# A change to a kernel

A Trainium2 kernel in raw Bass. Each change is traced through the code before it is run; then its result is given, and at the end why.

## The inputs

The reference program's inputs, by name, type and shape:

~~~text
x: float32 [625, 768]
src: int32 [10000]
dst: int32 [10000]
edge_type_34: int32 [10000]
edge_type_8: int32 [10000]
L0_gnn_W1: float32 [8, 768, 768]
L0_gnn_root1: float32 [768, 768]
L0_gnn_b1: float32 [768]
L0_gnn_W2: float32 [8, 768, 768]
L0_gnn_root2: float32 [768, 768]
L0_gnn_b2: float32 [768]
L1_gnn_W_rel: float32 [34, 768, 768]
L1_gnn_W_root: float32 [768, 768]
L1_gnn_b_rgcn: float32 [768]
L1_gnn_W_gcn: float32 [768, 768]
L1_gnn_b_gcn: float32 [768]
L2_gnn_W1: float32 [768, 768]
L2_gnn_a_src1: float32 [8, 96]
L2_gnn_a_dst1: float32 [8, 96]
L2_gnn_b1: float32 [768]
L2_gnn_W2: float32 [768, 768]
L2_gnn_a_src2: float32 [1, 768]
L2_gnn_a_dst2: float32 [1, 768]
L2_gnn_b2: float32 [768]
L3_gnn_W: float32 [64, 64]
L3_gnn_attn_l: float32 [1, 12, 64]
L3_gnn_attn_r: float32 [1, 12, 64]
L3_gnn_W_res: float32 [64, 64]
~~~

## The kernel

This version passes the check below. Parts that the changes do not touch are left out, as marked.

~~~python
from contextlib import ExitStack
import concourse.bass as bass
from concourse import mybir
ALU = mybir.AluOpType
ACT = mybir.ActivationFunctionType
AX = mybir.AxisListType
F32 = mybir.dt.float32
F32R = mybir.dt.float32r
F16 = mybir.dt.float16
I32 = mybir.dt.int32
P = 128
N, D, E = 625, 768, 10000
NG = -(-N // P)
NP = NG * P
# ... lines 15 to 17 left out
EP, EC = 125, 80
# ... lines 19 to 21 left out
H3, C3 = 12, 64
# ... lines 23 to 33 left out
def gnn_kernel(nc, a, out):
    ctx = ExitStack()
    with ctx:
# ... lines 37 to 55 left out
        alT = arena[0:H3, 7680:8320]
        rowZ = arena[:, 8320:9600].rearrange("p (b n) -> p b n", b=2)
        mx_scr = [arena[:, o:o + NP] for o in (7040, 9600, 10240)]
        hrow = arena[0:2 * NG, 10880:10880 + 2 * P].rearrange("p (b n) -> p b n", b=2)
# ... lines 60 to 66 left out
        RC = 10
# ... lines 68 to 131 left out
        oh_s = sb("oh_s", [P, 2, NP], F16)
# ... lines 133 to 142 left out
        ident = sb("ident", [P, P])
        iota = sb("iota", [P, P + 2])
        iota16 = sb("iota16", [P, NP + 1], F16)
# ... lines 146 to 153 left out
        al = sb("al", [P, 3, NG, H3])
        mxt = sb("mxt", [P, 2, NG])
        mz = sb("mz", [P, 2, NG])
        mcol = sb("mcol", [P, 2, 2, NG])
# ... lines 158 to 162 left out
        ps = ctx.enter_context(nc.psum_tensor("ps", [P, 8, 512], F32))
        psf = ps[:].rearrange("p b n -> p (b n)")
        U = nc.dram_tensor("U", [R1 * NP, D], F32, kind="Internal").ap()
        UMAIN = R1 * TO * P
        urow_d = nc.dram_tensor("urow_d", [R1 * NP, 1], F32, kind="Internal").ap()
        h_d = nc.dram_tensor("h_d", [NP, D], F32, kind="Internal").ap()
        kinv_d = nc.dram_tensor("kinv_d", [NP, R0 + R1], F32, kind="Internal").ap()
        rows_d = nc.dram_tensor("rows_d", [3, H3, NP], F32, kind="Internal").ap()
        terms_d = nc.dram_tensor("terms_d", [3, H3, 2, NP], F32, kind="Internal").ap()
        S = {n: sem(n) for n in (
            "x_in edges_in dve_nop w64_in consts vec_ok ln_var ln_std ln_h hT_tp hT_hi hT_lo "
            "w_hi w_lo steps evac pool_idx pool_nop msg_hi msg_lo agg_pe acc_out "
# ... lines 175 to 178 left out
            "elu_v elu_m elu_e bd_z bd_tp bd_ok ft_mm ft_ev chain out_st").split()}
# ... lines 180 to 184 left out
        v_st = [sem(f"v_st{j}") for j in range(2)]
        k_in = [sem("k_in0"), sem("k_in1")]
        g_in = [sem(f"g_in{b}") for b in range(GB)]
# ... lines 188 to 193 stand in the diff
        Q_GCN = Q_L1 + 2 * (R1 + 1)
        Q_G1, Q_G2 = Q_GCN + 2, Q_GCN + 4
        Q_END = Q_G2 + 2
# ... lines 197 to 205 left out
        def lists_at(k, j=None, i=None):
            if i is None:
                return [r for n in range(5) for r in lists_at(k, None, 5 * j + n)]
            return [R1 // 2 * k + r for r in sides_at(R1 // 2, i)]
        ZR = 288
        ZN = 2 * 2 * (R0 - 1)
        assert ZN * ZR >= UMAIN - R0 * NP
        def each_further(eng, n_ov, steps):
            with eng.Fori(0, NV // NVB) as b:
                with eng.If(b * NVB < n_ov):
                    with eng.Fori(0, NVB) as i:
                        with eng.If(b * NVB + i < n_ov):
                            steps(b * NVB + i)
        def sums(c0, g=None):
            if g is None:
                return ps[:, 0:NG, :] if c0 == 0 else psf[:, 512 * NG:512 * NG + 256 * NG].rearrange("p (g n) -> p g n", g=NG)
            return psf[:, ds(512 * g, 512)] if c0 == 0 else psf[:, ds(512 * NG + 256 * g, 256)]
        @block.sync
        def _(sp):
# ... lines 225 to 227 left out
            for k, name in enumerate(("src", "dst", "edge_type_8", "edge_type_34")):
                sp.dma_start(e_i[:, k, :], a[name].rearrange("(p c) -> p c", c=EC)).then_inc(S["edges_in"], 16)
            for k, name in enumerate(("L3_gnn_W", "L3_gnn_W_res")):
                for i in range(2):
                    sp.dma_start(w64[:, k, 64 * i:64 * i + 64], a[name]).then_inc(S["w64_in"], 16)
            def load(it, o, src):
                sp.wait_ge(S["w_lo"], o + 2 * it + 1)
                sp.dma_start(raw[:, o % 2], src).then_inc(w_in[o % 2], 16)
# ... lines 236 to 239 left out
            def store(it, o, r, hf):
                for g in range(NG):
                    sp.wait_ge(S["evac"], 5 * (o + 2 * it) + g + 3)
                    sp.dma_start(U[ds(r * NP + g * P, P), hf * HALF:(hf + 1) * HALF], ust[:, g, :]).then_inc(u_st[g], 16)
            def phase(Wr, root, o, nr, after):
                def pair(it):
                    for j in range(2):
                        load(it, o + 2 + j, rel(Wr, it + 1, j))
                        store(it, o + j, it, j)
                        f = 2 * it + j + (0 if o == Q_C1 else ZN // 2)
                        sp.dma_start(U[ds(f * ZR + R0 * NP, ZR), :].rearrange("r (c n) -> (r c) n", n=256).rearrange("(t p) n -> p t n", p=96),
                                     z16[0:96].bitcast(F32).unsqueeze(1).to_broadcast([96, ZR * D // 256 // 96, 256])
                                     ).then_inc(S["u_zero"], 16)
                lo = 0
                if o == Q_C1:
                    with sp.Fori(0, 5) as it:
                        pair(it)
# ... lines 257 to 259 left out
                if o == Q_C2:
# ... lines 261 to 263 left out
                    sp.dma_start(urow_d.rearrange("(r n) o -> r (n o)", n=NP), urow).then_inc(S["urow_st"], 16)
# ... lines 265 to 272 left out
            def vector(name, v):
                if v >= 2:
                    sp.wait_ge(S["vec_ok"], v - 1)
                src = a[name]
                if len(src.shape) == 2:
                    src = src.rearrange("h c -> (h c)")
                elif len(src.shape) == 3:
                    src = src.rearrange("o h c -> (o h c)")
                sp.dma_start(vec[:, v % 2, :], src.partition_broadcast(P)).then_inc(v_in[v % 2], 16)
# ... lines 282 to 322 left out
            def attention(n, v, bias):
                H, s = HEADS[n][0], A[n]
                sp.wait_ge(s["row_cp"], 1)
                sp.dma_start(rows_d[n, 0:H, :], alT[0:H, :]).then_inc(s["row_st"], 16)
# ... lines 327 to 331 left out
                def head(it, j, more):
                    hd = 2 * it + j
                    sp.wait_ge(s["row_cp"], hd + 2)
                    sp.dma_start(terms_d[n, ds(hd, 1)].rearrange("o k (g p) -> (o k g) p", p=P), hrow[:, j, :]).then_inc(s["row_st"], 16)
# ... lines 336 to 367 left out
        def _(pool):
            pool.memset(x[:, NG - 1, :], 0.0).then_inc(S["consts"], 1)
            pool.memset(ident[:], 0.0).then_inc(S["consts"], 1)
# ... lines 371 to 385 left out
            pool.iota(iota16[:], [[1, NP + 1]], base=0, channel_multiplier=0, allow_small_or_imprecise_dtypes=True).then_inc(S["consts"], 1)
            pool.iota(iota128[:], [[P, EC]], base=0, channel_multiplier=0, allow_small_or_imprecise_dtypes=True).then_inc(S["consts"], 1)
# ... lines 388 to 472 left out
            def q_tiles(n):
                H, s = HEADS[n][0], A[n]
# ... lines 475 to 491 left out
        def _(act):
            cp, rl = ACT.Copy, ACT.Relu
            def split(it, o):
                act.wait_ge(w_in[o % 2], 16 * (it + o // 2 + 1))
                act.wait_ge(S["steps"], 5 * (o + 2 * it) + 5)
                act.activation(w_hi[:, o % 2], raw[:, o % 2], cp).then_inc(S["w_hi"], 1)
            def evac(it, o, g, dst, stored):
                s = 5 * (o + 2 * it) + g
                act.wait_ge(S["steps"], s + 11)
                if stored is not None:
                    act.wait_ge(u_st[g], stored)
                act.activation(dst, ps[:, (o + g) % 2, 0:HALF] if len(dst.shape) == 2 else
                               ps[:, (o + g) % 2, 0:HALF].rearrange("p (h c) -> p h c", h=dst.shape[1]), cp).then_inc(S["evac"], 1)
# ... lines 505 to 507 left out
            def transpose(k, fn):
                for kt in range(KT):
                    act.wait_ge(S["hT_tp"], KT * k + kt + 1)
                    b = 2 * (kt % 2)
                    act.activation(hT_hi[:, kt, :], psf[:, 512 * b:512 * b + NP], fn).then_inc(S["hT_hi"], 1)
            def phase(o, nr, st):
                def pair(it, first=False):
                    for j in range(2):
                        split(it, o + j + 1)
                        for g in range(NG):
                            evac(it, o + j, g, ust[:, g, :], None if first and j == 0 else 16 * (st + 2 * it + j))
# ... lines 519 to 531 left out
            def relations(o, st):
# ... lines 533 to 538 left out
                def pair(it, last):
                    for rr in range(2):
                        for j in range(2):
                            end = last and rr == 1
                            if not (end and j == 1):
                                act.wait_ge(w_in[1 - j], 16 * (2 * it + rr + j + Q_REL // 2 + 1))
                                act.wait_ge(S["steps"], S_REL + 4 * TC * it + TC * (2 * rr + j) + 10)
                                act.activation(w_hi[:, 1 - j], raw[:, 1 - j], cp).then_inc(S["w_hi"], 1)
                            for g in range(TC):
                                k = TC * (2 * rr + j) + g
                                act.wait_ge(S["steps"], S_REL + 4 * TC * it + k + 11)
                                act.wait_ge(u_st[TC * j + g], 16 * (2 * it + rr + st))
                                act.activation(ust[:, TC * j + g, :], ps[:, g, 0:HALF], cp).then_inc(S["evac"], 1)
                                if TC * j + g < 3 and not end:
                                    hc_part(it + rr, 1 - rr, TC * j + g)
# ... lines 554 to 562 left out
            def further():
# ... lines 564 to 567 left out
                def tile(c):
                    r = act.value_load(ov[0:1, 0, ds(c, 1)], min_val=0, max_val=R1 - 1)
                    k = act.value_load(ov[0:1, 1, ds(c, 1)], min_val=0, max_val=TO - 1)
                    for j in range(2):
                        act.wait_ge(vw_in[j], 16 * c + 16)
                        act.activation(w_hi[:, j], raw[:, j], cp).then_inc(S["v_hi"], 1)
# ... lines 574 to 576 left out
                    for j in range(2):
                        act.wait_ge(S["v_mm"], 2 * c + j + 1)
                        act.wait_ge(v_st[j], 16 * c + 16)
                        act.activation(ust[:, j, :], ps[:, j, 0:HALF], cp).then_inc(S["v_ev"], 1)
# ... lines 581 to 584 left out
                split(0, Q_GCN)
            def messages(ph):
                with act.Fori(0, NT // GU) as it:
                    for o in range(GU):
# ... lines 589 to 591 left out
                        act.activation(msg_hi[:, o % MB, :], gat[:, o % GB, :], cp,
# ... lines 593 to 598 left out
            split(0, 0)
# ... lines 600 to 611 left out
            for s in range(NG):
                act.wait_ge(S["ct_tp"], s + 1)
                b = 4 + 2 * (s % 2)
                act.activation(CT[:, s, :], psf[:, 512 * b:512 * b + NP], cp).then_inc(S["ct_cp"], 1)
            act.wait_ge(S["deg_ok"], 1)
            act.activation(std[:], deg[:], ACT.Sqrt).then_inc(S["deg_sq"], 1)
            transpose(3, cp)
            def dense(q, dst):
                for k in range(2):
                    if q + k + 1 < Q_SPLIT[q]:
                        split(0, q + k + 1)
# ... lines 623 to 627 left out
            act.wait_ge(S["ln_c"], 1)
            act.activation(CT, CT, ACT.Ln).then_inc(S["ln_cc"], 1)
            dense(Q_G1, lambda g, k: R[:, g, 0:H2 * (C2 + 1)].rearrange("p (h c) -> p h c", c=C2 + 1)[:, 4 * k:4 * k + 4, 0:C2])
# ... lines 631 to 649 stand in the diff
                        act.wait_ge(s[f"rd{j % 2}"], 16 * (it + j // 2) + 16)
                    act.wait_ge(s["p_ok"], 10 * it + i + 6)
                    act.activation(zt[:, t, :], rowZ[:, j % 2, :], ACT.Identity,
                                   bias=al[:, 0, t, ds(2 * it + j, 1)]).then_inc(s["z_ok"], 1)
                def e(it, i):
# ... lines 655 to 657 left out
                    if t in ADD_DVE:
                        act.wait_ge(s["d_ok"], len(by_dve) * (2 * it + j) + by_dve.index(t) + 1)
                    else:
                        act.wait_ge(s["q_ok"], len(by_pool) * (2 * it + j) + by_pool.index(t) + 1)
                    if H > 1:
                        act.wait_ge(s["o_mm"], 10 * it + i + 1)
                    act.activation(out_tile(i % 2, i % NG), zt[:, i % NG, :], ACT.Exp).then_inc(s["p_ok"], 1)
                def heads(it, m, last):
                    for i in range(m):
# ... lines 667 to 669 left out
                        if i % NG == 3 and not last:
                            head_rows(n, it + 1, i // NG)
                for i in range(3):
                    z(0, i)
                if H == 1:
                    heads(0, NG, True)
                else:
                    with act.Fori(0, H // 2 - 1) as it:
# ... lines 678 to 683 stand in the diff
            split(0, Q_G2)
# ... lines 685 to 703 stand in the diff
            n_chain = [0]
            def link(ins):
# ... lines 706 to 722 left out
            def transpose(k, relu):
                for kt in range(KT):
                    dve.wait_ge(S["hT_hi"], KT * k + kt + 1)
                    b = 2 * (kt % 2)
                    src, hi = psf[:, 512 * b:512 * b + NP], hT_hi[:, kt, :].bitcast(F32)
                    if relu:
                        dve.scalar_tensor_tensor(hT_lo[:, kt, :], src, 0.0, hi, ALU.max, ALU.subtract).then_inc(S["hT_lo"], 1)
                    else:
                        dve.tensor_tensor(hT_lo[:, kt, :], src, hi, ALU.subtract).then_inc(S["hT_lo"], 1)
            def split(it, o):
                dve.wait_ge(S["w_hi"], o + 2 * it + 1)
                dve.tensor_tensor(w_lo[:, o % 2], raw[:, o % 2], w_hi[:, o % 2].bitcast(F32), ALU.subtract).then_inc(S["w_lo"], 1)
            def sort(between):
# ... lines 736 to 744 left out
                dve.tensor_copy(rs[:], pre[:, :, EC - 1]).then_inc(S["srt_rs"], 1)
# ... lines 746 to 764 left out
                link(dve.tensor_scalar(pos_i[:], pos[:], -1.0, None, ALU.add))
                link(dve.tensor_single_scalar(hi_i[:], pos_i[:], 7, ALU.arith_shift_right))
                link(dve.tensor_copy(hi_f[:], hi_i[:]))
# ... lines 768 to 775 stand in the diff
                        dve.wait_ge(S["srt_mm"], s - 1)
                    dve.tensor_tensor(oh_lo[0:EP, b], lo_f[:, c0:c0 + RC].unsqueeze(2).to_broadcast([EP, RC, P]),
                                      iota[0:EP, 1:P + 1].unsqueeze(1).to_broadcast([EP, RC, P]), ALU.is_equal)
                    link(dve.tensor_tensor(oh_hi[0:EP], hi_f[:, c0:c0 + RC].unsqueeze(2).to_broadcast([EP, RC, NT]),
                                           iota[0:EP, 0:NT].unsqueeze(1).to_broadcast([EP, RC, NT]), ALU.is_equal))
                    dve.tensor_tensor(val_hi[0:EP, b], oh_hi[0:EP].unsqueeze(2).to_broadcast([EP, RC, 4, NT]),
                                      vals[:, c0:c0 + RC, :].unsqueeze(3).to_broadcast([EP, RC, 4, NT]), ALU.mult).then_inc(S["srt_rhs"], 1)
                dve.wait_ge(S["srt_mm"], EC // RC)
# ... lines 784 to 786 left out
                for k in range(2):
                    ins = dve.scalar_tensor_tensor(ix_f[:, k, :], tab[:, 2 + k, :], float(NP), tab[:, 0, :], ALU.mult, ALU.add)
# ... lines 789 to 793 left out
                    ins = dve.tensor_scalar(grp_p[:, :, k], grp_f[:].rearrange("p (t k) -> p t k", k=GB)[:, :, k], float(8 ** k), None, ALU.mult)
                link(ins)
                link(dve.tensor_reduce(grp_f[:, 0:NT // GB], grp_p[:], AX.X, ALU.add))
# ... lines 797 to 805 stand in the diff
                ins.then_inc(S["cnt_oh"], 1)
            def counted():
# ... lines 808 to 818 left out
            def c_side(part):
                def side(it, stride, o):
# ... lines 821 to 825 left out
                    n = NP if part == 0 else CW
                    dve.tensor_scalar(oh_s[:, o % 2, 0:n], iota16[:, 1 + CW * part:1 + CW * part + n], tab[:, 0, ds(t, 1)],
                                      None, ALU.is_equal).then_inc(S["c_oh"], 1)
                return side
            def messages(ph):
                with dve.Fori(0, NT // GU) as it:
# ... lines 832 to 839 left out
            def sources():
                dve.wait_ge(S["c_pe"], NT + 2)
                dve.tensor_scalar(has[:, 0:512], ps[0:R1, 7, :], 1.0, None, ALU.min)
                link(dve.tensor_scalar(has[:, 512:NP], ps[0:R1, 2, CW:CW + NP - 512], 1.0, None, ALU.min))
                link(dve.tensor_tensor_scan(rank, has, has, 0.0, ALU.add, ALU.max))
                dve.tensor_tensor(key, rank, has, ALU.mult)
                link(dve.tensor_scalar(urow, rank, float(TC * P), ubase[0:R1, 1:2], ALU.is_gt, ALU.mult))
# ... lines 847 to 858 stand in the diff
                place, rel = ov_f[:, 2, 0:NV], ov_f[:, 3, 0:NV]
                link(dve.tensor_reduce(rel, ov_cmp, AX.X, ALU.add))
                link(dve.tensor_scalar(place, rel, float(R1), None, ALU.is_ge))
                link(dve.scalar_tensor_tensor(place, rel, 2.0 * R1, place, ALU.is_ge, ALU.add))
                link(dve.scalar_tensor_tensor(rel, place, -float(R1), rel, ALU.mult, ALU.add))
                dve.tensor_copy(ov[:, 0, 0:NV], rel)
                dve.tensor_copy(ov[:, 1, 0:NV], place)
                dve.tensor_copy(ov[:, 0, NV:NV + 1], ov_f[:, 1, TO * R1 - 1:TO * R1]).then_inc(S["ov_ok"], 1)
# ... lines 867 to 881 left out
            def relations(o, v, stride, side):
                split(0, o + 1)
                bias(o, v, 0)
                split(0, o + 2)
# ... lines 886 to 889 left out
                for t in range(LEAD):
                    side(0, stride, t)
                def pair(it, sides, last=False):
                    for rr in range(2):
                        for j in range(2):
                            end = last and rr == 1
                            if not (end and j == 1):
                                dve.wait_ge(S["w_hi"], Q_REL + 4 * it + 2 * rr + j + 2)
                                dve.tensor_tensor(w_lo[:, 1 - j], raw[:, 1 - j], w_hi[:, 1 - j].bitcast(F32), ALU.subtract).then_inc(S["w_lo"], 1)
                            for g in range(TC):
                                if TC * j + g < 3 and not end:
                                    hc_part(it + rr, 1 - rr, TC * j + g)
                                if sides:
                                    for t in sides_at(stride, TC * (2 * rr + j) + g, 4 * TC):
                                        if not (isinstance(it, int) and stride * it + t + LEAD >= NT):
                                            side(it, stride, t + LEAD)
                lo = (NT - LEAD) // stride
                with dve.Fori(0, lo) as it:
                    pair(it, True)
                pair(lo, True)
                with dve.Fori(lo + 1, R1 // 2 - 1) as it:
                    pair(it, False)
                pair(R1 // 2 - 1, False, True)
                counts_out(1)
            def further():
# ... lines 915 to 931 left out
                split(0, Q_GCN)
            def phase(o, nr, v, stride=0, side=None):
                def ahead(it, t):
                    if not (isinstance(it, int) and stride * it + t + LEAD >= NT):
                        side(it, stride, t + LEAD)
                def pair(it, sides):
                    for j in range(2):
                        split(it, o + j + 1)
                        if sides:
                            for i in range(5 * j, 5 * j + 5):
                                for t in sides_at(stride, i):
                                    ahead(it, t)
                lo = 0
                if side:
                    for t in range(LEAD):
                        side(0, stride, t)
                    lo = (NT - LEAD) // stride
                    with dve.Fori(0, lo) as it:
                        pair(it, True)
                    pair(lo, True)
                    lo += 1
# ... lines 953 to 963 stand in the diff
                    dve.tensor_copy(lidx[:], ps[:, 7, 0:TC * R1]).then_inc(S["l_ix"], 1)
# ... lines 965 to 973 stand in the diff
                    with dve.Fori(5, lo) as it:
                        for j in range(2):
                            split(it, o + j + 1)
# ... lines 977 to 980 left out
                    dve.wait_ge(S["w_done"], NT // GB + 2)
                if lo < nr:
# ... lines 983 to 988 stand in the diff
                dve.wait_ge(S["vec_ok"], v + 1)
            def counts_out(part):
                dve.wait_ge(S["c_pe"], NT * (part + 1) + 2)
                dve.tensor_copy(C[:, :, CW * part:CW * (part + 1)], ps[:, 2:2 + NG, 0:CW]).then_inc(S["acc_out"], 1)
            def sums_out(ph, into_x):
                dve.wait_ge(S["agg_pe"], NT * (ph + 1) + MB)
                for c0, c1 in ((0, 512), (512, D)):
                    ins = dve.tensor_tensor((R if into_x else h)[:, :, c0:c1], R[:, :, c0:c1], sums(c0), ALU.add)
                if into_x:
                    link(ins)
                    ins = dve.tensor_tensor(x[:], x[:], R[:, :, 0:D], ALU.add)
# ... lines 1000 to 1008 left out
            split(0, 0)
# ... lines 1010 to 1043 left out
            for k in range(2):
                if Q_GCN + k + 1 < Q_SPLIT[Q_GCN]:
                    split(0, Q_GCN + k + 1)
            dve.wait_ge(v_in[1], 32)
            dve.tensor_tensor(x[:], x[:], vec[:, 1, :].unsqueeze(1).to_broadcast([P, NG, D]), ALU.add).then_inc(S["vec_ok"], 1)
            dve.wait_ge(S["vec_ok"], 4)
            dve.wait_ge(S["evac"], 5 * (Q_GCN + 2) + 2)
            for g in range(NG):
                dve.tensor_scalar(R[:, g, 0:D], R[:, g, 0:D], dinv[:, g:g + 1], None, ALU.mult).then_inc(S["gcn_y"], 1)
# ... lines 1053 to 1065 left out
            dve.tensor_tensor(CT, CT, h[:, :, 0:NP], ALU.add).then_inc(S["ct_ln"], 1)
            def heads_of(n, g):
                H, c = HEADS[n]
                return R[:, g, 0:H * (c + 1)].rearrange("p (h c) -> p h c", c=c + 1) if H > 1 else R[:, g, 0:c].unsqueeze(1)
            def scores(n, v, parts):
                H, c = HEADS[n]
                for k in range(2):
                    dve.wait_ge(v_in[(v + k) % 2], 16 * ((v + k) // 2 + 1))
                for g, h0, h1, done, value in parts:
                    dve.wait_ge(done, value)
                    t = [arena[:, 2560 + 1280 * k:2560 + 1280 * k + (h1 - h0) * c].rearrange("p (h c) -> p h c", c=c) for k in range(2)]
                    for k in range(2):
                        ins = dve.tensor_tensor(t[k], heads_of(n, g)[:, h0:h1, 0:c],
                                                vec[:, (v + k) % 2, h0 * c:h1 * c].rearrange("p (h c) -> p h c", c=c), ALU.mult)
                    link(ins)
                    for k in range(2):
                        ins = dve.tensor_reduce(al[:, k, g, h0:h1], t[k], AX.X, ALU.add)
                    link(ins)
                dve.sem_inc(A[n]["al_ok"], 1)
                dve.sem_inc(S["vec_ok"], 2)
                link(dve.tensor_scalar(al[:, 2, :, 0:H], al[:, 0, :, 0:H], 0.2, None, ALU.mult))
            def maximum(n, it, j, groups):
# ... lines 1088 to 1102 left out
                if NG - 1 in groups:
# ... lines 1104 to 1107 left out
                    if not first:
                        dve.wait_ge(s["row_tp"], hd)
# ... lines 1110 to 1112 left out
                    dve.tensor_tensor(mcol[:, j, 0, :].unsqueeze(2), d, m, ALU.subtract).then_inc(s["mx_ok"], 1)
# ... lines 1114 to 1127 left out
            def head_out(n, it, j, put, steps):
                H, c = HEADS[n]
# ... lines 1130 to 1139 left out
            def all_heads(n, put, steps):
                H = HEADS[n][0]
                def pair(it, first, last):
                    for i in range(2 * NG):
                        leaky(n, it, i)
                        if i % NG < 3 and not last:
                            maximum(n, it + 1, i // NG, ((0, 1), (2, 3), (4,))[i % NG])
                        if i == 3 and not first:
                            head_out(n, it - 1, 1, put, steps)
                        if i == NG + 3:
                            head_out(n, it, 0, put, steps)
                for j in range(2):
                    maximum(n, 0, j, range(NG))
                pair(0, True, False)
                with dve.Fori(1, H // 2 - 1) as it:
                    pair(it, False, False)
                pair(H // 2 - 1, False, True)
                head_out(n, H // 2 - 1, 1, put, steps)
# ... lines 1158 to 1161 left out
            scores(0, 4, [(g, H2 // 2 * k, H2 // 2 * (k + 1), S["evac"], 5 * (Q_G1 + k) + g + 3) for k in range(2) for g in range(NG)])
# ... lines 1163 to 1165 left out
            link(dve.tensor_tensor(h[:], h[:], vec[:, 0, :].unsqueeze(1).to_broadcast([P, NG, D]), ALU.add))
            dve.sem_inc(S["vec_ok"], 1)
            dve.tensor_scalar(R[:, :, 0:D], h[:], 0.0, None, ALU.min).then_inc(S["elu_m"], 1)
# ... lines 1169 to 1171 left out
            dve.scalar_tensor_tensor(h[:], R[:, :, 0:D], -1.0, h[:], ALU.add, ALU.add).then_inc(S["elu_v"], 1)
            dve.wait_ge(S["elu_v"], 1)
            dve.memset(R[:, :, D:D + 1], 1.0).then_inc(S["bd_ok"], 1)
            split(0, Q_G2)
            transpose(5, False)
            split(0, Q_G2 + 1)
            dve.wait_ge(S["w_lo"], Q_G2 + 4)
            scores(1, 7, [(g, 0, 1, S["evac"], 5 * (Q_G2 + 1) + g + 3) for g in range(NG)])
# ... lines 1180 to 1183 left out
            link(dve.tensor_tensor(x[:], x[:], vec[:, 1, :].unsqueeze(1).to_broadcast([P, NG, D]), ALU.add))
# ... lines 1185 to 1192 left out
                    ins = dve.scalar_tensor_tensor(x[:, g, cols], ps[:, b + k, 0:HALF], rz[:, 0, g:g + 1], x[:, g, cols], ALU.mult, ALU.add)
                ins.then_inc(A[1]["o_ev"], 1)
            dve.wait_ge(A[1]["o_ev"], NG)
# ... lines 1196 to 1203 stand in the diff
                dve.tensor_tensor(t, o, r, ALU.mult).then_inc(s["o_r"], 1)
                dve.wait_ge(s["o_r"], base + 3)
                dve.tensor_tensor(t, t, h[:, :, cols], ALU.add).then_inc(s["o_r"], 1)
# ... lines 1207 to 1212 left out
        def _(pe):
            def transpose(k):
                for kt in range(KT):
                    b = 2 * (kt % 2)
                    if kt >= 2:
                        pe.wait_ge(S["hT_lo"], KT * k + kt - 1)
                    for g in range(NG):
                        ins = pe.transpose(psf[:, 512 * b + P * g:512 * b + P * (g + 1)], h[:, g, P * kt:P * (kt + 1)], ident[:])
                    ins.then_inc(S["hT_tp"], 1)
            def step(it, o, g):
                s = 5 * (o + 2 * it) + g
                if g == 0:
                    pe.wait_ge(S["w_lo"], o + 2 * it + 3)
                pe.wait_ge(S["evac"], s + 1)
                acc = ps[:, (o + g) % 2, 0:HALF]
                product(acc, (hT_hi, hT_lo), o % 2, slice(P * g, P * (g + 1))).then_inc(S["steps"], 1)
# ... lines 1229 to 1242 left out
            def c_side(part):
                def side(it, stride, o):
# ... lines 1245 to 1248 left out
                    if part == 0:
                        pe.matmul(ps[0:R1, 7, :], oh_rr[:, b, :], oh_s[:, b, 0:512], start=False, stop=True, skip_group_check=True)
                        pe.matmul(ps[0:R1, 2, CW:CW + NP - 512], oh_rr[:, b, :], oh_s[:, b, 512:NP], start=False, stop=True, skip_group_check=True)
                    pe.matmul(bank(g, CW), oh_d[:, b, :], oh_s[:, b, 0:CW], start=False, stop=True, skip_group_check=True).then_inc(S["c_pe"], 1)
                return side
            def messages(ph, q, i):
                pe.wait_ge(S["evac"], 5 * q + 2)
                clear(i, range(8))
                with pe.Fori(0, NT // GU) as it:
                    for o in range(GU):
# ... lines 1259 to 1261 left out
                        for part in (msg_hi, msg_lo):
                            for c0, c1 in ((0, 512), (512, D)):
# ... lines 1264 to 1266 left out
            def sort(beside):
                for s in range(EC // RC):
                    pe.wait_ge(S["srt_rhs"], s + 1)
                    for c in range(RC):
                        ins = pe.matmul(ps[:, 5, 0:4 * NT], oh_lo[0:EP, s % 2, c, :], val_hi[0:EP, s % 2, c].rearrange("p v n -> p (v n)"),
                                        start=(s + c == 0), stop=(s * RC + c == EC - 1))
                    ins.then_inc(S["srt_mm"], 1)
                    beside(s)
# ... lines 1275 to 1279 left out
            def phase(o, nr, stride=0, side=None):
                def pair(it, sides):
                    for j in range(2):
                        for g in range(NG):
                            step(it, o + j, g)
                            if sides:
                                for t in sides_at(stride, 5 * j + g):
                                    if not (isinstance(it, int) and stride * it + t >= NT):
                                        side(it, stride, t)
                lo = 0
                if side:
                    lo = NT // stride
                    with pe.Fori(0, lo) as it:
                        pair(it, True)
                    pair(lo, True)
                    pair(lo + 1, False)
                    lo += 2
                    keys()
                    for it in range(lo, nr):
                        for i in range(2 * NG):
                            step(it, o + i // NG, i % NG)
                            for r in lists_at(it - lo, None, i):
                                node_list(r, r % 2)
# ... lines 1303 to 1312 stand in the diff
                    with pe.Fori(0, 2) as it:
                        for i in range(2 * NG):
                            step(it, o + 6 + i // NG, i % NG)
# ... lines 1316 to 1319 left out
                if lo < nr:
                    with pe.Fori(lo, nr) as it:
                        pair(it, False)
                for j in range(2):
                    for g in range(NG):
                        step(0, o + 2 * nr + j, g)
            def keys():
                pe.wait_ge(S["key_ok"], 1)
                pe.wait_ge(S["acc_out"], 2)
                for g in range(NG):
                    pe.transpose(ps[:, 3, R1 * g:R1 * (g + 1)], key[:, P * g:P * (g + 1)], ident[0:R1, 0:R1])
                pe.transpose(ps[0:1, 3, R1 * NG:R1 * (NG + 1)], rank[:, NP - 1:NP], ident[0:R1, 0:R1]).then_inc(S["key_tp"], 1)
                pe.matmul(ps[:, 7, :], z16[:, 0:P], z16[:], start=True, stop=True)
# ... lines 1333 to 1339 left out
            def product(acc, part, j, kt_rows):
                n = 0
                for kt in range(KT):
                    hi, lo = (t[:, kt, kt_rows] for t in part)
                    for l, r in ((hi, w_hi), (hi, w_lo), (lo, w_hi)):
                        ins = pe.matmul(acc, l, r[:, j, kt, :], start=(n == 0), stop=(n == 3 * KT - 1))
                        n += 1
                return ins
            def relations(stride, side):
                def hc_part(it, j, i):
# ... lines 1350 to 1352 left out
                    for k in range(2):
                        kt = 2 * i + k
                        for g in range(TC):
                            ins = pe.transpose(ps[:, 7, P * (TC * k + g):P * (TC * k + g + 1)],
                                               src_rows[:, TC * j + g, P * kt:P * (kt + 1)], ident[:])
                    ins.then_inc(S["hc_tp"], 1)
                for j in range(2):
                    for g in range(NG):
                        step(0, Q_L1 + j, g)
# ... lines 1362 to 1364 left out
                def pair(it, sides, last=False):
                    for rr in range(2):
                        for j in range(2):
                            for g in range(TC):
                                k = TC * (2 * rr + j) + g
                                if g == 0:
                                    pe.wait_ge(S["w_lo"], Q_REL + 4 * it + 2 * rr + j + 3)
                                if j + g == 0:
                                    pe.wait_ge(S["hc_lo"], 6 * it + 3 * rr + 4)
                                pe.wait_ge(S["evac"], S_REL + 4 * TC * it + k + 1)
                                product(ps[:, g, 0:HALF], hc[rr], j, slice(P * g, P * (g + 1))).then_inc(S["steps"], 1)
                                if TC * j + g < 3 and not (last and rr == 1):
                                    hc_part(it + rr, 1 - rr, TC * j + g)
                                if sides:
                                    for t in sides_at(stride, k, 4 * TC):
                                        side(it, stride, t)
# ... lines 1381 to 1387 left out
                pe.sem_inc(S["steps"], S_SKIP)
# ... lines 1389 to 1410 left out
            pe.sem_inc(S["steps"], 10)
# ... lines 1412 to 1417 left out
            for k in range(2):
                ins = pe.transpose(ps[:, 4, 64 * k:64 * k + 64], w64[:, k, :], ident[0:64, 0:64])
# ... lines 1420 to 1441 left out
            for s in range(NG):
# ... lines 1443 to 1445 left out
                for g in range(NG):
                    ins = pe.transpose(psf[:, 512 * b + P * g:512 * b + P * (g + 1)], C[:, g, P * s:P * (s + 1)], ident[:])
# ... lines 1448 to 1450 left out
            for k in range(2):
                for g in range(NG):
                    step(0, Q_GCN + k, g)
            pe.wait_ge(S["gcn_y"], NG)
            pe.wait_ge(S["ct_cp"], NG)
            for i in range(2 * NG):
# ... lines 1457 to 1462 left out
                pe.matmul(acc, ident[:], R[:, j, cols], start=False, stop=True).then_inc(S["gcn_mm"], 1)
# ... lines 1464 to 1466 left out
            for k in range(2):
                for g in range(NG):
                    step(0, Q_G1 + k, g)
            def rows(n):
# ... lines 1471 to 1487 stand in the diff
                for m, v in (("o_mm", 2), ("o_ev", 2)):
                    pe.sem_inc(s[m], v)
# ... lines 1490 to 1500 left out
                with pe.Fori(0, H // 2 - 1) as it:
                    for j in range(2):
                        for t in range(NG):
                            one(it, j, t)
                            if t == 2:
                                head_rows(n, it + 1, j)
                for j in range(2):
                    for t in range(NG):
                        one(H // 2 - 1, j, t)
# ... lines 1510 to 1515 stand in the diff
            pe.wait_ge(S["hT_lo"], 6 * KT)
            for k in range(2):
# ... lines 1518 to 1523 stand in the diff
                if g >= 2:
                    pe.wait_ge(A[1]["o_ev"], g - 1)
                for k, (c0, c1) in enumerate(((0, HALF), (HALF, D + 1))):
# ... lines 1527 to 1530 left out
            pe.wait_ge(S["ln_h"], 4 * NG)
            transpose(6)
# ... lines 1533 to 1548 stand in the diff
    import concourse.bacc as _bacc
    from concourse import mybir as _mybir
    from concourse.bass_utils import run_bass_kernel_spmd as _run
# ... lines 1552 to 1557 left out
    out = nc.dram_tensor("out_x", (N, D), _mybir.dt.float32, kind="ExternalOutput").ap()
# ... lines 1559 to 1561 left out
~~~

## The check

Each version is built for the chip and then run in the instruction-level simulator with its race detector on. The run must end, and the outputs must be finite and agree with the reference within bounds. A version can fail by a data race, a semaphore race, a deadlock, NaN or inf, wrong values, a read of memory that it has not written, or a refusal by the build. The simulator fills memory that was never written with NaN and refuses most reads of bytes that still belong to an earlier tile. The race detector takes semaphore waits and drains, with what follows from them, as order. Queue order serves between TensorE's matmuls and transposes, except in the row-tile case below; on another engine it does not order a compute instruction's write after an earlier compute instruction's read, whatever the distance. It also counts as data races, when nothing orders them, two engines on one PSUM bank and 32-partition quadrant, reads included; two matmuls from different row tiles of one tiling mode into one bank and quadrant; and two Pool instructions in which different Q7 cores both read or both write the same 16 partitions, the cores being counted from each operand's start partition. A wait on an engine's compute instruction covers its earlier compute instructions. Most reads of SBUF or PSUM bytes last written under another tensor's name are refused, padding included.

## Change 1, to the kernel above

~~~diff
--- before.py
+++ after.py
@@ -188,6 +188,7 @@
         A = [{m: sem(f"{m}_{n}") for m in ("al_ok row_tp row_cp row_st rs0 rd0 rm0 mx mx_ok q_ok z_ok l_ok d_ok p_ok o_mm o_ev"
                                            + (" rs1 rd1 rm1 o_r" if n != 1 else "")).split()} for n in range(3)]
         ADD_DVE = ()
+        FT_BANK = (0, 4, 6)
         HEADS = ((H2, C2), (1, D), (H3, C3))
         Q_C1, Q_C2 = 0, 2 * (R0 + 1)
         Q_L1 = 2 * Q_C2
@@ -631,19 +632,17 @@
             def rows(n):
                 H, s = HEADS[n][0], A[n]
                 act.wait_ge(s["row_tp"], 1)
-                act.activation(alT[0:H, :], psf[0:H, 0:NP], cp).then_inc(s["row_cp"], 1)
+                act.activation(alT[0:H, :], psf[0:H, 1024:1024 + NP], cp).then_inc(s["row_cp"], 1)
             def head_rows(n, it, j):
                 s = A[n]
                 hd = 2 * it + j
                 if not (isinstance(it, int) and it == 0):
                     act.wait_ge(s["row_st"], 16 * hd)
                 act.wait_ge(s["row_tp"], hd + 2)
-                act.activation(hrow[:, j, :], ps[0:2 * NG, 2 + j, 0:P], cp).then_inc(s["row_cp"], 1)
+                act.activation(hrow[:, j, :], ps[0:2 * NG, 5, 256 + P * j:256 + P * (j + 1)], cp).then_inc(s["row_cp"], 1)
             def tiles_(n, out_tile):
                 H, s = HEADS[n][0], A[n]
                 act.sem_inc(s["z_ok"], 10)
-                for j in range(min(H, 2)):
-                    head_rows(n, 0, j)
                 def z(it, i):
                     j, t = i // NG, i % NG
                     if t == 0:
@@ -678,6 +677,8 @@
                         heads(it, 2 * NG, False)
                     heads(H // 2 - 1, 2 * NG, True)
             rows(0)
+            for j in range(2):
+                head_rows(0, 0, j)
             tiles_(0, lambda b, t: pt[:, b, :])
             act.wait_ge(S["elu_m"], 1)
             act.activation(R[:, :, 0:D], R[:, :, 0:D], ACT.Exp).then_inc(S["elu_e"], 1)
@@ -685,19 +686,23 @@
             transpose(5, cp)
             dense(Q_G2, lambda g, k: R[:, g, k * HALF:(k + 1) * HALF])
             rows(1)
+            head_rows(1, 0, 0)
             tiles_(1, lambda b, t: h[:, t, 0:NP])
             ln(3)
             transpose(6, rl)
             for i in range(2 * NG):
-                g = i // 2
+                g = i % NG
                 act.wait_ge(S["ft_mm"], i + 1)
-                src = psf[:, 1024 * (i % 4):1024 * (i % 4) + D]
-                if i % 2 == 0:
+                src = psf[:, FT_BANK[i % 3] * 512:FT_BANK[i % 3] * 512 + D]
+                if i < NG:
                     act.activation(R[:, g, :].rearrange("p (h c) -> p h c", c=C3 + 1)[:, :, 0:C3],
                                    src.rearrange("p (h c) -> p h c", c=C3), cp).then_inc(S["ft_ev"], 1)
                 else:
                     act.activation(h[:, g, :], src, cp).then_inc(S["ft_ev"], 1)
-            rows(2)
+                if i == NG + 1:
+                    rows(2)
+                if i >= 2 * NG - 2:
+                    head_rows(2, 0, i - 2 * NG + 2)
             tiles_(2, lambda b, t: pt[:, b, :])
         @block.vector
         def _(dve):
@@ -768,8 +773,8 @@
                 link(dve.scalar_tensor_tensor(lo_f[:], hi_f[:], -float(P), pos[:], ALU.mult, ALU.add))
                 for s in range(EC // RC):
                     b, c0 = s % 2, s * RC
-                    if s in (1, 4):
-                        between(s // 4)
+                    if s in (1, 4, 6):
+                        between((1, 4, 6).index(s))
                     if s >= 1:
                         dve.wait_ge(S["srt_rhs"], s)
                     if s >= 2:
@@ -797,9 +802,10 @@
                 dve.tensor_copy(grp[:], grp_f[:, 0:NT // GB]).then_inc(S["srt_tab"], 1)
             def one_hot_dst(b, t):
                 return dve.tensor_scalar(oh_d[:, b, :], iota16[:, 1:P + 1], tab[:, 1, ds(t, 1)], None, ALU.is_equal)
-            def one_hots():
+            def one_hots(between):
                 dve.tensor_tensor(oh_all, iota[:, 1:P + 1].unsqueeze(1).to_broadcast([P, NT, P]),
                                   tab[:, 1, :].unsqueeze(2).to_broadcast([P, NT, P]), ALU.is_equal)
+                between()
                 for k, n, o in ((2, R0, 0), (3, R1, R0)):
                     ins = dve.tensor_tensor(oh_r[:, :, o:o + n], iota[:, 0:n].unsqueeze(1).to_broadcast([P, NT, n]),
                                             tab[:, k, :].unsqueeze(2).to_broadcast([P, NT, n]), ALU.is_equal)
@@ -847,12 +853,13 @@
                 link(dve.scalar_tensor_tensor(urow, rank, ubase[0:R1, 0:1], urow, ALU.add, ALU.add))
                 dve.sem_inc(S["key_ok"], 1)
                 counts_out(0)
-            def further_list():
+            def keys():
                 dve.wait_ge(S["key_tp"], 1)
                 dve.tensor_copy(keyT[:].rearrange("p t r -> p (t r)"), ps[:, 3, 0:NG * R1])
                 for k in range(TO):
                     ins = dve.tensor_scalar(ov_f[:, 0, R1 * k:R1 * (k + 1)], ps[0:1, 3, NG * R1:(NG + 1) * R1], float((TC + k) * P), None, ALU.is_gt)
                 link(ins)
+            def further_list():
                 link(dve.tensor_tensor_scan(ov_f[:, 1, :], ov_f[:, 0, :], ov_f[:, 0, :], 0.0, ALU.add, ALU.max))
                 link(dve.tensor_tensor(ov_cmp, ov_f[:, 1, :].unsqueeze(1).to_broadcast([1, NV, TO * R1]),
                                        iota[0:1, 0:NV].unsqueeze(2).to_broadcast([1, NV, TO * R1]), ALU.is_le))
@@ -953,11 +960,12 @@
                     sources()
                     pair(lo, False)
                     lo += 1
-                    further_list()
+                    keys()
                     for it in range(lo, nr):
                         for j in range(2):
-                            split(it, o + j + 1)
-                            for r in lists_at(it - lo, j):
+                            for n, r in enumerate(lists_at(it - lo, j)):
+                                if n == 2:
+                                    split(it, o + j + 1)
                                 list_one_hot(r, r % 2)
                     lo = nr
                     dve.wait_ge(S["l_pe"], R1 + 2)
@@ -965,9 +973,9 @@
                 if o == Q_C1:
                     split(0, o + 1)
                     sort(lambda k: split(0, o + 2 + k))
-                    one_hots()
-                    split(0, o + 4)
-                    with dve.Fori(2, 5) as it:
+                    one_hots(lambda: split(0, o + 5))
+                    split(0, o + 6)
+                    with dve.Fori(3, 5) as it:
                         pair(it, False)
                     counted()
                     lo = 5 + NT // GU // 2
@@ -983,6 +991,8 @@
                     with dve.Fori(lo, nr) as it:
                         pair(it, False)
                 split(0, o + 2 * nr + 1)
+                if side:
+                    further_list()
                 split(0, o + 2 * nr + 2)
                 bias(o + 2 * nr, v, 0)
                 bias(o + 2 * nr, v, 1).then_inc(S["vec_ok"], 1)
@@ -1196,8 +1206,7 @@
             dve.memset(R[:, :, :].rearrange("p g (h c) -> p g h c", c=C3 + 1)[:, :, :, C3:C3 + 1], 1.0).then_inc(S["bd_ok"], 1)
             ln(3)
             transpose(6, True)
-            scores(2, 10, [(g, 0, H3, S["ft_ev"], 2 * g + 1) for g in range(NG)])
-            dve.wait_ge(S["ft_ev"], 2 * NG)
+            scores(2, 10, [(g, 0, H3, S["ft_ev"], g + 1) for g in range(NG)])
             def residual(hd, o, r, s, base):
                 t = kinv[:]
                 cols = ds(hd * C3, C3)
@@ -1303,10 +1312,12 @@
                     lo = nr
                 if o == Q_C1:
                     pair(0, False)
-                    sort(lambda k: step(0, o + 2 + k // NG, k % NG))
-                    for k in range(EC // RC, 2 * NG):
-                        step(0, o + 2 + k // NG, k % NG)
-                    pair(2, False)
+                    def steps(k0, k1):
+                        for k in range(k0, k1):
+                            step(0, o + 2 + k // NG, k % NG)
+                    n = EC // RC
+                    sort(lambda k: steps(3 * k // 2, 3 * (k + 1) // 2))
+                    steps(3 * n // 2, 4 * NG)
                     pe.wait_ge(S["srt_tab"], 1)
                     pe.wait_ge(S["cnt_oh"], 1)
                     pe.matmul(ps[:, 6, :], z16[:, 0:P], z16[:], start=True, stop=True)
@@ -1471,17 +1482,15 @@
                 H, s = HEADS[n][0], A[n]
                 pe.wait_ge(s["al_ok"], 1)
                 for g in range(NG):
-                    ins = pe.transpose(psf[0:H, P * g:P * (g + 1)], al[:, 0, g, 0:H], ident[:])
+                    ins = pe.transpose(psf[0:H, 1024 + P * g:1024 + P * (g + 1)], al[:, 0, g, 0:H], ident[:])
                 ins.then_inc(s["row_tp"], 1)
-                for j in range(min(H, 2)):
-                    head_rows(n, 0, j)
             def head_rows(n, it, j):
                 s = A[n]
                 hd = 2 * it + j
                 if not (isinstance(it, int) and it == 0):
                     pe.wait_ge(s["row_cp"], hd)
                 pe.wait_ge(s["mx_ok"], hd + 1)
-                pe.transpose(ps[0:2 * NG, 2 + j, 0:P], mcol[:, j].rearrange("p k g -> p (k g)"), ident[:]).then_inc(s["row_tp"], 1)
+                pe.transpose(ps[0:2 * NG, 5, 256 + P * j:256 + P * (j + 1)], mcol[:, j].rearrange("p k g -> p (k g)"), ident[:]).then_inc(s["row_tp"], 1)
             def tiles_(n):
                 H, c = HEADS[n]
                 s = A[n]
@@ -1510,6 +1519,8 @@
             for n in range(3):
                 pe.sem_inc(A[n]["p_ok"], 10)
             rows(0)
+            for j in range(2):
+                head_rows(0, 0, j)
             tiles_(0)
             pe.wait_ge(S["elu_v"], 1)
             transpose(5)
@@ -1518,6 +1529,7 @@
                 for g in range(NG):
                     step(0, Q_G2 + k, g)
             rows(1)
+            head_rows(1, 0, 0)
             pe.wait_ge(A[1]["p_ok"], NG + 10)
             for g in range(NG):
                 b = 4 + 2 * (g % 2)
@@ -1533,16 +1545,19 @@
             pe.wait_ge(S["hT_lo"], 7 * KT)
             pe.wait_ge(S["bd_ok"], 1)
             for i in range(2 * NG):
-                g, k = i // 2, i % 2
-                if i >= 4:
-                    pe.wait_ge(S["ft_ev"], i - 3)
+                g, k = i % NG, i // NG
+                if i >= 3:
+                    pe.wait_ge(S["ft_ev"], i - 2)
                 for kt in range(KT):
-                    o = 1024 * (i % 4) + P * kt
+                    o = FT_BANK[i % 3] * 512 + P * kt
                     rows_ = slice(P * g, P * (g + 1))
                     for m, (l, r) in enumerate(((hT_hi, bd_hi), (hT_hi, bd_lo), (hT_lo, bd_hi))):
                         ins = pe.matmul(psf[:, o:o + P], l[:, kt, rows_], r[:, k, :], start=(m == 0), stop=(m == 2))
                 ins.then_inc(S["ft_mm"], 1)
-            rows(2)
+                if i == NG + 1:
+                    rows(2)
+                if i >= 2 * NG - 2:
+                    head_rows(2, 0, i - 2 * NG + 2)
             tiles_(2)
 def kernel(**inputs):
     import numpy as _np
~~~

### Trace

1. Hunks in order.
 - `FT_BANK = (0, 4, 6)`: a Python tuple of PSUM bank numbers.
 - ACT `rows`: reads psf columns 1024 to 1664 (banks 2 and 3) instead of 0 to 640.
 - ACT `head_rows`: reads bank 5, columns 256 + 128j, instead of bank 2+j. The first two calls leave `tiles_` and go to the callers.
 - ACT feature loop: all R groups first (i 0 to 4), then h; three slots; `rows(2)` after i=6, `head_rows(2,0,j)` after i=8 and i=9.
 - DVE `sort`: `between` at s 1, 4 and 6. `one_hots` takes a callback. Splits renumbered.
 - DVE `further_list` divided into `keys` and a later part; list loop runs the split before its third list.
 - DVE `scores(2)` waits `ft_ev` g+1; the wait for 2*NG is gone.
 - PE sort steps re-paced; PE `rows`, `head_rows` and feature loop mirror ACT.

2. Sort pacing: can PE and DVE wait on each other? PE `beside(k)` runs steps 3k//2 to 3(k+1)//2: k=0 gives step 0, k=1 gives 1 and 2, k=3 gives 4 and 5, k=6 gives 9, k=7 gives 10 and 11. After the sort, `steps(12, 20)` completes products o+2 to o+5, the same products as before. Step 5 opens product o+3 in `beside(3)`, and step 10 opens o+4 in `beside(7)`. Each open needs its `w_lo`. DVE gives split o+2 at s=1, o+3 at s=4 and o+4 at s=6. `beside(3)` at step 5 thus waits for split o+3. DVE reaches s=4's `between` after `srt_rhs` of s=3 and `srt_mm` of at most s=2's wait (s-1 = 2), both met before `beside(3)`. No circle there.

3. What does ACT need for those splits? `act.wait_ge(S["steps"], 5 * (o + 2 * it) + 5)`, with `pe.sem_inc(S["steps"], 10)` as head start, means product q-2 has finished. Split o+4 needs product o+2, steps 0 to 4; step 4 is in `beside(3)`, well before s=6 needs it. Split o+5 in `one_hots` needs steps 5 to 9; step 9 is in `beside(6)`, before the eighth `srt_mm` that DVE awaited. Split o+6 needs steps 10 to 14, for which o+4 suffices. `Fori(3, 5)` then begins with o+7. The numbering is continuous and the wait on `cnt_oh` follows step 19, needing only o+5. This place closes.

4. `keys` and `further_list`: is `ov_f[:, 0]` complete before the scan reads it? `keys` ends with `link(ins)`, and the scan in `further_list` comes later on the same engine. The bank 3 reads stay early, where they were, under `key_tp`. The body of `link` is left out; its use after the last writer is the same as before. `ov_ok` merely arrives later, and its readers in `further` come in a later phase. The list loop's `n == 2` needs at least three lists per j; the constants R1 and `sides_at` are left out, so only the intent is seen: a list set of R1//2 split over ten places. No fault is shown.

5. `scores(2)`: R group g is now feature i=g, evacuated as `ft_ev` g+1, which the new wait matches. Readers of h (`tensor_tensor(t, t, h[:, :, cols], ...)`) come after DVE has followed ACT's later work in `tiles_`, which sits behind the feature loop on ACT. That closes the removed wait for h. Whether it also ordered PSUM is taken up in step 8.

6. PE feature slots: i uses bank pair 0-1, 4-5 or 6-7. At i=3 PE waits `ft_ev` 1, so feature 0 has left banks 0-1; at i=9 it waits 7, so feature 6 has left. `rows(2)` writes banks 2 and 3, last used by `transpose(6)`, whose ACT and DVE readers are covered by `hT_lo` at 7*KT. Fine.

7. `head_rows`, first call pair for n=0, by hand. Formerly j=0 was in bank 2 and j=1 in bank 3. Now both are in bank 5, partitions 0 to 9, quadrant 0. PE runs `head_rows(0, 0, 0)`: no `row_cp` wait because `it` is the integer 0; `wait_ge(mx_ok, 1)`; transpose into columns 256 to 384; `row_tp` becomes 2. PE then runs `head_rows(0, 0, 1)`: again no `row_cp` wait; `wait_ge(mx_ok, 2)`; transpose into columns 384 to 512. ACT meanwhile waits `row_tp` 2 and reads bank 5, columns 256 to 384, then signals `row_cp` 2. Does anything order that read before PE's second transpose? The only candidate is `mx_ok` 2, raised by DVE after `maximum(n, 0, 1, ...)`. DVE's printed waits there concern `row_tp`, a PE count; parts of `maximum` are left out. In PE's code no wait for `row_cp` 2 stands between the two transposes. Even for later heads `pe.wait_ge(s["row_cp"], hd)` proves only that head hd-2 was copied (head hd's copy raises `row_cp` to hd+2), a distance that suited two banks. So ACT's read of head 0 and PE's write of head 1 meet in one bank and quadrant, unordered. The Trainium skill's PSUM page says that the rule goes by bank and quadrant, not address: disjoint columns still collide. The race detector counts such a pair.

8. Second instance, n=2. Feature i=7 lies in banks 4-5 (bank 5, columns 0 to 256). PE at i=8 awaits only `ft_ev` 6, then `head_rows(2, 0, 0)` writes bank 5 after `mx_ok` 1. That count derives from ACT's `rows(2)`, issued after feature 6, and from `scores`' `ft_ev` 5. ACT's read of feature 7 follows `rows(2)` and raises `ft_ev` 8, which no printed line awaits before the write. The removed `dve.wait_ge(S["ft_ev"], 2 * NG)` would have carried such an order into `mx_ok`, although here it would also have waited for evacuations that come after `head_rows` on PE.

9. n=1: one head only, and the output products in banks 4 to 7 wait `p_ok` NG+10, which ACT raises after its bank 5 copy. This one holds.

10. Weighing. The sort and key moves keep their waits. Operands are legal: a fp32 transpose output of 128 columns inside one bank, and ACT reads from PSUM. The transposed values themselves go to separate columns, so wrong values are less likely than a reported conflict. First met is the n=0 pair in step 7, PE's transpose of head 1 against ACT's copy of head 0 in bank 5; step 8 follows later. The left-out part of `maximum` would have to wait on `row_cp` 2, or on something that follows it, to rescue the first, and nothing printed suggests it. The forecast is a data race on a PSUM bank.

Verdict before the run: it fails with a data race (chance of passing: 8 in 100).

### Result

The version failed with a data race.

~~~text
PsumBankConflict: PSUM bank conflict (core 0): PE WRITE(ps) and the earlier Activation READ(ps) both use PSUM bank 5, partitions 0-31, and nothing orders them: the earlier instruction is Activation instruction #880 and engine PE is only synchronized with Activation instructions through #879.
Prior Instruction I-3065 : ACT Activation wait:S[row_tp_0]>=2 out=[dt.float32@arena_set+10880:[[11136, 10], [1, 128]]] in=[dt.float32@ps_set+2816:[[4096, 10], [1, 128]], 0, 1, 0] func=ActivationFunctionType.Copy  update:S[row_cp_0]++1
Current Instruction I-14829 :  PE Matmult wait:S[mx_ok_0]>=2 out=[dt.float32@ps_set+2944:[[4096, 10], [1, 128]]] in=[dt.float32@ident_set:[[128, 128], [1, 128]], dt.float32@mcol_set+10:[[20, 128], [1, 10]]] start_tensor_calc=True stop_tensor_calc=True is_transpose=True tile_size=(128, 32) tile_position=(0, 0)  update:S[row_tp_0]++1
~~~

## Trying a fix

Step 7 found it: Activation #880 is head 0's copy (ps+2816), the current Matmult head 1's transpose (ps+2944), both bank 5; `mx_ok_0>=2` reaches only #879. Banks `2 + j` separate them and mend step 8; rows share those banks, hence the added `row_cp` wait.

~~~diff
--- before.py
+++ after.py
@@ -640,5 +640,5 @@
                     act.wait_ge(s["row_st"], 16 * hd)
                 act.wait_ge(s["row_tp"], hd + 2)
-                act.activation(hrow[:, j, :], ps[0:2 * NG, 5, 256 + P * j:256 + P * (j + 1)], cp).then_inc(s["row_cp"], 1)
+                act.activation(hrow[:, j, :], ps[0:2 * NG, 2 + j, 0:P], cp).then_inc(s["row_cp"], 1)
             def tiles_(n, out_tile):
                 H, s = HEADS[n][0], A[n]
@@ -1490,6 +1490,8 @@
                 if not (isinstance(it, int) and it == 0):
                     pe.wait_ge(s["row_cp"], hd)
+                else:
+                    pe.wait_ge(s["row_cp"], 1)
                 pe.wait_ge(s["mx_ok"], hd + 1)
-                pe.transpose(ps[0:2 * NG, 5, 256 + P * j:256 + P * (j + 1)], mcol[:, j].rearrange("p k g -> p (k g)"), ident[:]).then_inc(s["row_tp"], 1)
+                pe.transpose(ps[0:2 * NG, 2 + j, 0:P], mcol[:, j].rearrange("p k g -> p (k g)"), ident[:]).then_inc(s["row_tp"], 1)
             def tiles_(n):
                 H, c = HEADS[n]
~~~

Adjacent heads use different banks, and `row_cp` at hd covers head hd-2 in the same bank. Features avoid banks 2 and 3. The new wait needs only the copy in `rows`, which ACT issues before any head copy, so it closes no circle. The remaining risk is a hidden second fault: without the wait for `ft_ev` 2*NG, `maximum` may touch arena bytes still used beside the features. That weighs moderately. Chance of passing: 77 in 100.

The patched version failed with a data race.

~~~text
PsumBankConflict: PSUM bank conflict (core 0): PE WRITE(ps) and the earlier Activation READ(ps) both use PSUM bank 6, partitions 0-31, and nothing orders them: the earlier instruction is Activation instruction #1015 and engine PE is only synchronized with Activation instructions through #1013. Two engines may not access one 2048-byte PSUM bank within the same 32-partition quadrant at the same time, reads included and whether or not their bytes overlap (here partitions 0-127 on Activation and 0-127 on PE): the bank is one single-ported RAM per partition and the hardware does not arbitrate. On trn2 the NEFF runs to completion and NRT reports TRAINIUM_NC_ERROR_TYPE_PSUM_COLLISION (NRT_EXEC_COMPLETED_WITH_ERR, code 1004), a colliding read can return corrupted data and a colliding Activation or DVE write is mostly dropped; measured for every pairing of a PE write, an Activation read or write and a DVE read or write in one block, clean across quadrants and across banks. Order the two with a semaphore wait, or put them on different banks. (neuron-cc's scheduler fences such pairs, in a pass 
~~~

### A second try, on top of the first

The first fault is gone; another that it hid now shows, in bank 6. In the `FT_BANK` loop only features 2, 5 and 8 use that bank. PE awaits `ft_ev` at most 7, feature 6's copy, and `row_cp` 1, the `rows(2)` copy after it. ACT then copies features 7 and 8, so #1013 and #1015 fit the `rows(2)` copy and feature 8's copy. The message is cut before its instructions; the PE write is likely in the left-out part of `tiles_(2)`. Formerly DVE's wait for `ft_ev` at `2 * NG` came before `mx_ok` and carried the order to PE; the change removed it. Restoring it would deadlock, since feature 9 follows PE's `head_rows(2, 0, 0)`. PE itself can await all ten copies before `tiles_(2)`. That also covers features 7 and 9, in banks 4, 5, 0 and 1.

~~~diff
--- before.py
+++ after.py
@@ -1561,4 +1561,5 @@
                 if i >= 2 * NG - 2:
                     head_rows(2, 0, i - 2 * NG + 2)
+            pe.wait_ge(S["ft_ev"], 2 * NG)
             tiles_(2)
 def kernel(**inputs):
~~~

ACT's ten feature copies need only `ft_mm` and, between them, `row_tp` 1 and 2, all raised by PE before this wait, so no circle forms. Every feature bank is then free before `tiles_(2)` writes. The early `scores` and `head_rows` stay. What remains is the left-out DVE, Pool and DMA use of the arena, or a later count in `tiles_(2)`, that leaned on the removed wait; the readers of `h` follow ACT's later work. Chance of passing: 84 in 100.

The patched version passed the check.

The runs confirm that both reported conflicts are gone in the simulator: the first pair no longer shares a bank, and the second is ordered. The patched version was not run on a chip. The head addresses and the `ft_ev` wait cure them. Try 2's site for PE's write remains a guess at left-out lines. The added `row_cp` wait is likely more order than needed. The bank 5 placement and some overlap of the last feature copies with `tiles_(2)` are given up.

## Why change 1 failed

The deciding rule, in the message and on the Trainium skill's PSUM page, goes by bank and quadrant, disjoint columns included. Before the change, `ps[0:2 * NG, 2 + j, 0:P]` gave each parity its own bank, which the `row_cp` distance of two suits.

The second fault falls under the same rule: the waits inside a ring of slots do not reach the copies of its last features. The last features have no successor there, so code after the loop that writes their banks needs other order after their copies, by its own wait or by one passed on from another engine. DVE's wait for all of them gave that before.

By that page a chip is harmed if the accesses overlap in time: PSUM_COLLISION is raised and colliding reads mostly return wrong data.

The trace in hindsight. The forecast was right. Step 7 decided it. Step 2 misnames one wait: `srt_mm` 2 is awaited at s=3, not at s=2.

Step 7 rested partly on left-out lines of `maximum`, where a wait on `row_cp` could have stood; the message settles that none orders the pair. Step 8's conflict, feature 7 in bank 5 against `head_rows(2, 0, 0)`, is likely, but no run reported it. The patched version lacks it, since the heads are back in banks 2 and 3.

Step 5 deferred the PSUM side of the removed `ft_ev` wait, and step 8 took it up for bank 5 only. The first try's run showed the same missing order in bank 6, and the second try supplied it on PE. Step 4 rested on left-out constants.

To carry over. When two alternating PSUM slots are moved into one bank, check that each write of one slot is ordered against the reads of the other: a wait that proves the copy two turns back suits two banks, and accesses to separate columns of one bank and quadrant can still collide. When a wait is removed, check also which later writers, on other engines too, leaned on it.
